# Edge-wise transformer attention: choice of the edge tiles whose value weighting GpSimd takes over from VectorE

A Trainium2 kernel in raw Bass, reviewed for correctness before it was run.

## The reference

~~~python
import numpy as np
import jax
import jax.numpy as jnp
def _softmax(x, axis=-1):
    return jax.nn.softmax(x, axis=axis)
def _gelu(x):
    return jax.nn.gelu(x, approximate=True)
def _silu(x):
    return jax.nn.silu(x)
def _sigmoid(x):
    return jax.nn.sigmoid(x)
def _layernorm(x, axis=-1, eps=1e-5):
    m = jnp.mean(x, axis=axis, keepdims=True)
    v = jnp.var(x, axis=axis, keepdims=True)
    return (x - m) / jnp.sqrt(v + eps)
def _scatter_add(tgt, idx, src, axis=0):
    return tgt.at[idx].add(src)
def _segment_sum(src, seg, n):
    return jax.ops.segment_sum(src, seg, n)
kernel_name = 'mk_adj_seq_d4_adj_128_a8b0b7'
def setup_inputs(seed: int = 0):
    np.random.seed(seed)
    _w = jnp.asarray
    def _rec_inputs():
        import jax
        import jax.numpy as jnp
        _gk = jax.random.key(seed)
        x = -0.0002928 + 1 * jax.random.normal(jax.random.fold_in(_gk, 1), (8, 2048, 128), jnp.float32)
        _w = (1.0 + jnp.arange(2048, dtype=jnp.float32)) ** -0.5
        _w = _w / _w.mean()
        _pij = jnp.clip(0.00390625 * _w[:, None] * _w[None, :], 0.0, 1.0)
        _a = jax.random.uniform(jax.random.fold_in(_gk, 2), (2048, 2048)) < _pij
        _a = jnp.logical_or(_a, jnp.eye(2048, dtype=bool))
        adj = _a.astype(jnp.int32)
        return x, adj
    x, adj = _rec_inputs()
    def _L0_gnn_setup():
        import jax, jax.numpy as jnp
        import numpy as np
        B, K, D = (16, 2048, 128)
        NEG_SLOPE = 0.2
        LN_EPS = 1e-05
        key = jax.random.key(seed)
        k0, k1, k2, k3, k4 = jax.random.split(key, 5)
        x = jax.random.normal(k0, (B, K, D), dtype=jnp.float32)
        adj = jax.random.randint(k1, (K, K), 0, 2, dtype=jnp.int32)
        adj = jnp.maximum(adj, jnp.eye(K, dtype=jnp.int32))
        W = jax.random.normal(k2, (D, D), dtype=jnp.float32) / np.sqrt(D)
        a_src = jax.random.normal(k3, (D,), dtype=jnp.float32) / np.sqrt(2 * D)
        a_dst = jax.random.normal(k4, (D,), dtype=jnp.float32) / np.sqrt(2 * D)
        ln_gamma = jnp.ones((D,), dtype=jnp.float32)
        ln_beta = jnp.zeros((D,), dtype=jnp.float32)
        return {'x': x, 'adj': adj, 'W': W, 'a_src': a_src, 'a_dst': a_dst, 'ln_gamma': ln_gamma, 'ln_beta': ln_beta}
    _L0_gnn_all = _L0_gnn_setup()
    _L0_gnn_in = {k: v for k, v in _L0_gnn_all.items() if k in ('W', 'a_src', 'a_dst', 'ln_gamma', 'ln_beta', )}
    del _L0_gnn_all
    def _L1_gnn_setup():
        import jax, jax.numpy as jnp
        import numpy as np
        IN_DIM = 128
        OUT_DIM = 128
        NUM_HEADS = 8
        HEAD_DIM = OUT_DIM // NUM_HEADS
        FFN_DIM = OUT_DIM * 2
        LN_EPS = 1e-05
        def _layer_norm(x, g, b):
            mu = jnp.mean(x, axis=-1, keepdims=True)
            var = jnp.var(x, axis=-1, keepdims=True)
            return (x - mu) * jax.lax.rsqrt(var + LN_EPS) * g + b
        key = jax.random.key(seed)
        ks = jax.random.split(key, 12)
        B, N = (4, 2048)
        s_in = 1.0 / np.sqrt(IN_DIM)
        s_out = 1.0 / np.sqrt(OUT_DIM)
        s_ffn = 1.0 / np.sqrt(FFN_DIM)
        return {'adj_matrix': jax.random.randint(ks[0], (N, N), 0, 2, dtype=jnp.int32), 'h': jax.random.normal(ks[1], (B, N, IN_DIM), dtype=jnp.float32), 'Wq': jax.random.uniform(ks[2], (IN_DIM, OUT_DIM), jnp.float32, -s_in, s_in), 'Wk': jax.random.uniform(ks[3], (IN_DIM, OUT_DIM), jnp.float32, -s_in, s_in), 'Wv': jax.random.uniform(ks[4], (IN_DIM, OUT_DIM), jnp.float32, -s_in, s_in), 'Wo': jax.random.uniform(ks[5], (OUT_DIM, OUT_DIM), jnp.float32, -s_out, s_out), 'bo': jnp.zeros((OUT_DIM,), jnp.float32), 'ln1_g': jnp.ones((OUT_DIM,), jnp.float32), 'ln1_b': jnp.zeros((OUT_DIM,), jnp.float32), 'W1': jax.random.uniform(ks[6], (OUT_DIM, FFN_DIM), jnp.float32, -s_out, s_out), 'b1': jnp.zeros((FFN_DIM,), jnp.float32), 'W2': jax.random.uniform(ks[7], (FFN_DIM, OUT_DIM), jnp.float32, -s_ffn, s_ffn), 'b2': jnp.zeros((OUT_DIM,), jnp.float32), 'ln2_g': jnp.ones((OUT_DIM,), jnp.float32), 'ln2_b': jnp.zeros((OUT_DIM,), jnp.float32)}
    _L1_gnn_all = _L1_gnn_setup()
    _L1_gnn_in = {k: v for k, v in _L1_gnn_all.items() if k in ('Wq', 'Wk', 'Wv', 'Wo', 'bo', 'ln1_g', 'ln1_b', 'W1', 'b1', 'W2', 'b2', 'ln2_g', 'ln2_b', )}
    del _L1_gnn_all
    def _L2_gnn_setup():
        import jax, jax.numpy as jnp
        import numpy as np
        IN_DIM = 128
        OUT_DIM = 128
        NUM_HEADS = 8
        HEAD_DIM = OUT_DIM // NUM_HEADS
        FFN_DIM = OUT_DIM * 2
        LN_EPS = 1e-05
        def _layer_norm(x, g, b):
            mu = jnp.mean(x, axis=-1, keepdims=True)
            var = jnp.var(x, axis=-1, keepdims=True)
            return (x - mu) * jax.lax.rsqrt(var + LN_EPS) * g + b
        key = jax.random.key(seed)
        ks = jax.random.split(key, 12)
        B, N = (4, 2048)
        s_in = 1.0 / np.sqrt(IN_DIM)
        s_out = 1.0 / np.sqrt(OUT_DIM)
        s_ffn = 1.0 / np.sqrt(FFN_DIM)
        return {'adj_matrix': jax.random.randint(ks[0], (N, N), 0, 2, dtype=jnp.int32), 'h': jax.random.normal(ks[1], (B, N, IN_DIM), dtype=jnp.float32), 'Wq': jax.random.uniform(ks[2], (IN_DIM, OUT_DIM), jnp.float32, -s_in, s_in), 'Wk': jax.random.uniform(ks[3], (IN_DIM, OUT_DIM), jnp.float32, -s_in, s_in), 'Wv': jax.random.uniform(ks[4], (IN_DIM, OUT_DIM), jnp.float32, -s_in, s_in), 'Wo': jax.random.uniform(ks[5], (OUT_DIM, OUT_DIM), jnp.float32, -s_out, s_out), 'bo': jnp.zeros((OUT_DIM,), jnp.float32), 'ln1_g': jnp.ones((OUT_DIM,), jnp.float32), 'ln1_b': jnp.zeros((OUT_DIM,), jnp.float32), 'W1': jax.random.uniform(ks[6], (OUT_DIM, FFN_DIM), jnp.float32, -s_out, s_out), 'b1': jnp.zeros((FFN_DIM,), jnp.float32), 'W2': jax.random.uniform(ks[7], (FFN_DIM, OUT_DIM), jnp.float32, -s_ffn, s_ffn), 'b2': jnp.zeros((OUT_DIM,), jnp.float32), 'ln2_g': jnp.ones((OUT_DIM,), jnp.float32), 'ln2_b': jnp.zeros((OUT_DIM,), jnp.float32)}
    _L2_gnn_all = _L2_gnn_setup()
    _L2_gnn_in = {k: v for k, v in _L2_gnn_all.items() if k in ('Wq', 'Wk', 'Wv', 'Wo', 'bo', 'ln1_g', 'ln1_b', 'W1', 'b1', 'W2', 'b2', 'ln2_g', 'ln2_b', )}
    del _L2_gnn_all
    def _L3_gnn_setup():
        import jax, jax.numpy as jnp
        import numpy as np
        B, K, D = (16, 2048, 128)
        NEG_SLOPE = 0.2
        LN_EPS = 1e-05
        key = jax.random.key(seed)
        k0, k1, k2, k3, k4 = jax.random.split(key, 5)
        x = jax.random.normal(k0, (B, K, D), dtype=jnp.float32)
        adj = jax.random.randint(k1, (K, K), 0, 2, dtype=jnp.int32)
        adj = jnp.maximum(adj, jnp.eye(K, dtype=jnp.int32))
        W = jax.random.normal(k2, (D, D), dtype=jnp.float32) / np.sqrt(D)
        a_src = jax.random.normal(k3, (D,), dtype=jnp.float32) / np.sqrt(2 * D)
        a_dst = jax.random.normal(k4, (D,), dtype=jnp.float32) / np.sqrt(2 * D)
        ln_gamma = jnp.ones((D,), dtype=jnp.float32)
        ln_beta = jnp.zeros((D,), dtype=jnp.float32)
        return {'x': x, 'adj': adj, 'W': W, 'a_src': a_src, 'a_dst': a_dst, 'ln_gamma': ln_gamma, 'ln_beta': ln_beta}
    _L3_gnn_all = _L3_gnn_setup()
    _L3_gnn_in = {k: v for k, v in _L3_gnn_all.items() if k in ('W', 'a_src', 'a_dst', 'ln_gamma', 'ln_beta', )}
    del _L3_gnn_all
    return {
        "x": x,
        "adj": adj,
        "L0_gnn_W": _L0_gnn_in["W"],
        "L0_gnn_a_src": _L0_gnn_in["a_src"],
        "L0_gnn_a_dst": _L0_gnn_in["a_dst"],
        "L0_gnn_ln_gamma": _L0_gnn_in["ln_gamma"],
        "L0_gnn_ln_beta": _L0_gnn_in["ln_beta"],
        "L1_gnn_Wq": _L1_gnn_in["Wq"],
        "L1_gnn_Wk": _L1_gnn_in["Wk"],
        "L1_gnn_Wv": _L1_gnn_in["Wv"],
        "L1_gnn_Wo": _L1_gnn_in["Wo"],
        "L1_gnn_bo": _L1_gnn_in["bo"],
        "L1_gnn_ln1_g": _L1_gnn_in["ln1_g"],
        "L1_gnn_ln1_b": _L1_gnn_in["ln1_b"],
        "L1_gnn_W1": _L1_gnn_in["W1"],
        "L1_gnn_b1": _L1_gnn_in["b1"],
        "L1_gnn_W2": _L1_gnn_in["W2"],
        "L1_gnn_b2": _L1_gnn_in["b2"],
        "L1_gnn_ln2_g": _L1_gnn_in["ln2_g"],
        "L1_gnn_ln2_b": _L1_gnn_in["ln2_b"],
        "L2_gnn_Wq": _L2_gnn_in["Wq"],
        "L2_gnn_Wk": _L2_gnn_in["Wk"],
        "L2_gnn_Wv": _L2_gnn_in["Wv"],
        "L2_gnn_Wo": _L2_gnn_in["Wo"],
        "L2_gnn_bo": _L2_gnn_in["bo"],
        "L2_gnn_ln1_g": _L2_gnn_in["ln1_g"],
        "L2_gnn_ln1_b": _L2_gnn_in["ln1_b"],
        "L2_gnn_W1": _L2_gnn_in["W1"],
        "L2_gnn_b1": _L2_gnn_in["b1"],
        "L2_gnn_W2": _L2_gnn_in["W2"],
        "L2_gnn_b2": _L2_gnn_in["b2"],
        "L2_gnn_ln2_g": _L2_gnn_in["ln2_g"],
        "L2_gnn_ln2_b": _L2_gnn_in["ln2_b"],
        "L3_gnn_W": _L3_gnn_in["W"],
        "L3_gnn_a_src": _L3_gnn_in["a_src"],
        "L3_gnn_a_dst": _L3_gnn_in["a_dst"],
        "L3_gnn_ln_gamma": _L3_gnn_in["ln_gamma"],
        "L3_gnn_ln_beta": _L3_gnn_in["ln_beta"],
    }
def reference(x, adj, L0_gnn_W, L0_gnn_a_src, L0_gnn_a_dst, L0_gnn_ln_gamma, L0_gnn_ln_beta, L1_gnn_Wq, L1_gnn_Wk, L1_gnn_Wv, L1_gnn_Wo, L1_gnn_bo, L1_gnn_ln1_g, L1_gnn_ln1_b, L1_gnn_W1, L1_gnn_b1, L1_gnn_W2, L1_gnn_b2, L1_gnn_ln2_g, L1_gnn_ln2_b, L2_gnn_Wq, L2_gnn_Wk, L2_gnn_Wv, L2_gnn_Wo, L2_gnn_bo, L2_gnn_ln1_g, L2_gnn_ln1_b, L2_gnn_W1, L2_gnn_b1, L2_gnn_W2, L2_gnn_b2, L2_gnn_ln2_g, L2_gnn_ln2_b, L3_gnn_W, L3_gnn_a_src, L3_gnn_a_dst, L3_gnn_ln_gamma, L3_gnn_ln_beta):
    import jax
    import jax.numpy as jnp
    def _L0_gnn_ref(x, adj, W, a_src, a_dst, ln_gamma, ln_beta):
        import jax, jax.numpy as jnp
        import numpy as np
        B, K, D = (16, 2048, 128)
        NEG_SLOPE = 0.2
        LN_EPS = 1e-05
        h = x @ W
        s_i = h @ a_src
        s_j = h @ a_dst
        e = s_i[:, :, None] + s_j[:, None, :]
        e = jnp.where(e >= 0, e, NEG_SLOPE * e)
        e = jnp.where(adj[None, :, :] == 0, -jnp.inf, e)
        att = jax.nn.softmax(e, axis=-1)
        att = jnp.nan_to_num(att, nan=0.0)
        out = jnp.einsum('bij,bjd->bid', att, h)
        y = out + x
        mu = jnp.mean(y, axis=-1, keepdims=True)
        var = jnp.mean((y - mu) ** 2, axis=-1, keepdims=True)
        return ln_gamma * (y - mu) * jax.lax.rsqrt(var + LN_EPS) + ln_beta
    def _L1_gnn_ref(adj_matrix, h, Wq, Wk, Wv, Wo, bo, ln1_g, ln1_b, W1, b1, W2, b2, ln2_g, ln2_b):
        import jax, jax.numpy as jnp
        import numpy as np
        IN_DIM = 128
        OUT_DIM = 128
        NUM_HEADS = 8
        HEAD_DIM = OUT_DIM // NUM_HEADS
        FFN_DIM = OUT_DIM * 2
        LN_EPS = 1e-05
        def _layer_norm(x, g, b):
            mu = jnp.mean(x, axis=-1, keepdims=True)
            var = jnp.var(x, axis=-1, keepdims=True)
            return (x - mu) * jax.lax.rsqrt(var + LN_EPS) * g + b
        B, N, _ = h.shape
        Q = (h @ Wq).reshape(B, N, NUM_HEADS, HEAD_DIM)
        K = (h @ Wk).reshape(B, N, NUM_HEADS, HEAD_DIM)
        V = (h @ Wv).reshape(B, N, NUM_HEADS, HEAD_DIM)
        scores = jnp.einsum('bnhd,bmhd->bhnm', Q, K) / jnp.sqrt(jnp.asarray(HEAD_DIM, jnp.float32))
        mask = (adj_matrix == 0)[None, None, :, :]
        scores = jnp.where(mask, -jnp.inf, scores)
        attn = jax.nn.softmax(scores, axis=-1)
        attn_out = jnp.einsum('bhnm,bmhd->bnhd', attn, V).reshape(B, N, OUT_DIM)
        x = h + (attn_out @ Wo + bo)
        x = _layer_norm(x, ln1_g, ln1_b)
        y = jax.nn.relu(x @ W1 + b1) @ W2 + b2
        x = _layer_norm(x + y, ln2_g, ln2_b)
        return x
    def _L2_gnn_ref(adj_matrix, h, Wq, Wk, Wv, Wo, bo, ln1_g, ln1_b, W1, b1, W2, b2, ln2_g, ln2_b):
        import jax, jax.numpy as jnp
        import numpy as np
        IN_DIM = 128
        OUT_DIM = 128
        NUM_HEADS = 8
        HEAD_DIM = OUT_DIM // NUM_HEADS
        FFN_DIM = OUT_DIM * 2
        LN_EPS = 1e-05
        def _layer_norm(x, g, b):
            mu = jnp.mean(x, axis=-1, keepdims=True)
            var = jnp.var(x, axis=-1, keepdims=True)
            return (x - mu) * jax.lax.rsqrt(var + LN_EPS) * g + b
        B, N, _ = h.shape
        Q = (h @ Wq).reshape(B, N, NUM_HEADS, HEAD_DIM)
        K = (h @ Wk).reshape(B, N, NUM_HEADS, HEAD_DIM)
        V = (h @ Wv).reshape(B, N, NUM_HEADS, HEAD_DIM)
        scores = jnp.einsum('bnhd,bmhd->bhnm', Q, K) / jnp.sqrt(jnp.asarray(HEAD_DIM, jnp.float32))
        mask = (adj_matrix == 0)[None, None, :, :]
        scores = jnp.where(mask, -jnp.inf, scores)
        attn = jax.nn.softmax(scores, axis=-1)
        attn_out = jnp.einsum('bhnm,bmhd->bnhd', attn, V).reshape(B, N, OUT_DIM)
        x = h + (attn_out @ Wo + bo)
        x = _layer_norm(x, ln1_g, ln1_b)
        y = jax.nn.relu(x @ W1 + b1) @ W2 + b2
        x = _layer_norm(x + y, ln2_g, ln2_b)
        return x
    def _L3_gnn_ref(x, adj, W, a_src, a_dst, ln_gamma, ln_beta):
        import jax, jax.numpy as jnp
        import numpy as np
        B, K, D = (16, 2048, 128)
        NEG_SLOPE = 0.2
        LN_EPS = 1e-05
        h = x @ W
        s_i = h @ a_src
        s_j = h @ a_dst
        e = s_i[:, :, None] + s_j[:, None, :]
        e = jnp.where(e >= 0, e, NEG_SLOPE * e)
        e = jnp.where(adj[None, :, :] == 0, -jnp.inf, e)
        att = jax.nn.softmax(e, axis=-1)
        att = jnp.nan_to_num(att, nan=0.0)
        out = jnp.einsum('bij,bjd->bid', att, h)
        y = out + x
        mu = jnp.mean(y, axis=-1, keepdims=True)
        var = jnp.mean((y - mu) ** 2, axis=-1, keepdims=True)
        return ln_gamma * (y - mu) * jax.lax.rsqrt(var + LN_EPS) + ln_beta
    x = _L0_gnn_ref(x, adj, L0_gnn_W, L0_gnn_a_src, L0_gnn_a_dst, L0_gnn_ln_gamma, L0_gnn_ln_beta)
    x = _L1_gnn_ref(adj, x, L1_gnn_Wq, L1_gnn_Wk, L1_gnn_Wv, L1_gnn_Wo, L1_gnn_bo, L1_gnn_ln1_g, L1_gnn_ln1_b, L1_gnn_W1, L1_gnn_b1, L1_gnn_W2, L1_gnn_b2, L1_gnn_ln2_g, L1_gnn_ln2_b)
    x = _L2_gnn_ref(adj, x, L2_gnn_Wq, L2_gnn_Wk, L2_gnn_Wv, L2_gnn_Wo, L2_gnn_bo, L2_gnn_ln1_g, L2_gnn_ln1_b, L2_gnn_W1, L2_gnn_b1, L2_gnn_W2, L2_gnn_b2, L2_gnn_ln2_g, L2_gnn_ln2_b)
    x = _L3_gnn_ref(x, adj, L3_gnn_W, L3_gnn_a_src, L3_gnn_a_dst, L3_gnn_ln_gamma, L3_gnn_ln_beta)
    return x
_drawn_inputs = setup_inputs
def setup_inputs(seed=0):
    import zlib
    import numpy as np
    out = dict(_drawn_inputs(seed))
    spreads = {'L0_gnn_ln_gamma': (1.0, 0.2),
     'L0_gnn_ln_beta': (0.0, 0.1),
     'L1_gnn_bo': (0.0, 0.1),
     'L1_gnn_ln1_g': (1.0, 0.2),
     'L1_gnn_ln1_b': (0.0, 0.1),
     'L1_gnn_b1': (0.0, 0.1),
     'L1_gnn_b2': (0.0, 0.1),
     'L1_gnn_ln2_g': (1.0, 0.2),
     'L1_gnn_ln2_b': (0.0, 0.1),
     'L2_gnn_bo': (0.0, 0.1),
     'L2_gnn_ln1_g': (1.0, 0.2),
     'L2_gnn_ln1_b': (0.0, 0.1),
     'L2_gnn_b1': (0.0, 0.1),
     'L2_gnn_b2': (0.0, 0.1),
     'L2_gnn_ln2_g': (1.0, 0.2),
     'L2_gnn_ln2_b': (0.0, 0.1),
     'L3_gnn_ln_gamma': (1.0, 0.2),
     'L3_gnn_ln_beta': (0.0, 0.1)}
    factors = {}
    for name, (base, spread) in spreads.items():
        noise = np.random.default_rng([zlib.crc32(name.encode()), seed]).standard_normal(out[name].shape)
        drawn = base * np.exp(spread * noise) if base else spread * noise
        out[name] = jnp.asarray(drawn.astype(out[name].dtype))
    for name, factor in factors.items():
        out[name] = (out[name] * factor).astype(out[name].dtype)
    return out
~~~

## The kernel before

This version passed the check below.

Parts that the change does not touch are left out, as marked.

~~~python
import concourse.bass as bass
from concourse import mybir
from contextlib import ExitStack
F32 = mybir.dt.float32
I32 = mybir.dt.int32
BF16 = mybir.dt.bfloat16
ONE_HOT = mybir.dt.uint8
ALU = mybir.AluOpType
ACT = mybir.ActivationFunctionType
AX = mybir.AxisListType
P = 128
B, N, D = 8, 2048, 128
RT = N // P
BD = B * D
HEADS, HD = 8, 16
FFN = 2 * D
FC = FFN // P
CMAX = 11
CREST = 10
EMAX = CMAX * P
BLK = 64
NBLK = N // BLK
COL_OFS, COL_ROW, COL_LOC = NBLK, NBLK + 1, NBLK + 2
TABW = NBLK + 3
ARENA = 33792
APART = 12288
BIG = 1.0e30
TINY = 1.0e-30
SLOPE = 0.2
EPS = 1e-5
KINDS = ("gat", "tf", "tf", "gat")
# ... lines 32 to 44 left out
class Semaphores:
    def __init__(self, nc):
        self.nc, self.made = nc, {}
    def get(self, name):
        if name not in self.made:
            self.made[name] = self.nc.alloc_semaphore(name)
# ... lines 51 to 63 left out
def build(nc, a, out, layers=4):
    ctx = ExitStack()
    with ctx:
        def sb(name, shape, dt=F32):
            return ctx.enter_context(nc.sbuf_tensor(name, shape, dt))
        def ps(name, shape):
            return ctx.enter_context(nc.psum_tensor(name, shape, F32))
        sems = Semaphores(nc)
        sem = sems.get
        xs = nc.dram_tensor("xs", (RT, P, BD), F32).ap()
        ao = nc.dram_tensor("ao", (RT, P, BD), F32).ap()
        qq = nc.dram_tensor("qq", (RT, P, BD), F32).ap()
        si = nc.dram_tensor("si", (RT, P, B), F32).ap()
        kk = nc.dram_tensor("kk", (N, BD), F32).ap()
        vv = nc.dram_tensor("vv", (N, BD), F32).ap()
        sj = nc.dram_tensor("sj", (N, B), F32).ap()
        starts = nc.dram_tensor("starts", (RT, EMAX + P), F32).ap()
# ... lines 81 to 427 left out
def project(nc, sem, carve, bank, pair, w, kind, L, ident, tile_rows, x_rows, qq, kk_by_row, vv_by_row, si, sj_by_row):
# ... lines 429 to 436 left out
    GROUPS = 2 * RT
# ... lines 438 to 553 left out
            if k < 3:
                copy_turned(n + 1, k + 1)
            evacuate(act, act.copy, n, k, evac_a, RT // 2 - 1, False)
    def vector(v):
        def turn(n, k, t, uses, first):
            evacuate(v, v.tensor_copy, n, k, evac_v, uses, first)
        for k in range(4):
            turn(k, k, k // 2, 0, True)
        with v.Fori(1, RT // 2) as i:
            for k in range(4):
                turn(4 * i + k, k, 2 * i + k // 2, i, False)
    return sync, tensor, scalar, vector
def attend(nc, sem, carve, bank, pair, kind, L, neighbour, spread_bits, select_bits, ident,
           starts, qq, kk, vv, si, sj, ao, fits, ones, adj_by_row, tile_rows):
    by_edge = attend_by_edge(nc, sem, carve, bank, pair, kind, L, neighbour, spread_bits, select_bits, ident,
                             starts, qq, kk, vv, si, sj, ao)
    dense = attend_dense(nc, sem, carve, bank, pair, kind, L, ident, qq, kk, vv, si, sj, ao, ones, adj_by_row, tile_rows)
    def either(eng, edge_program, dense_program):
        fit = eng.value_load(fits[0:1, 0:1], min_val=0, max_val=1)
        with eng.If(fit == 1):
            edge_program(eng)
        with eng.Else():
            dense_program(eng)
    with nc.Block() as block:
        @block.gpsimd
        def _(g):
            either(g, by_edge[0], dense[0])
        @block.sync
        def _(sp):
            either(sp, by_edge[1], dense[1])
        @block.tensor
        def _(pe):
            either(pe, by_edge[2], dense[2])
        @block.scalar
        def _(act):
            either(act, by_edge[3], dense[3])
        @block.vector
        def _(v):
            either(v, by_edge[4], dense[4])
def attend_dense(nc, sem, carve, bank, pair, kind, L, ident, qq, kk, vv, si, sj, ao, ones, adj_by_row, tile_rows):
    tf = kind == "tf"
    H = HEADS if tf else 1
    W = D // H
    SCALE = float(HD) ** -0.5 if tf else 1.0
    KT = N // P
    (keys, values, keys_turned, masked, probs, probs_turned, bias, adj_rows, q_tile, q_heads, o_stage, head_mask, top,
     shift, den, q_pair, k_pair) = carve((KT, D), (KT, D), (N,), (N,), (N,), (N,), (N,), (N,), (D,), (HEADS, P), (D,),
                                         (HEADS,), (1,), (1,), (1,), (P,), (N,))
    adj_rows = adj_rows.bitcast(I32)
    new = lambda name: sem(f"{name}{L}")
    made, adj_in, kv_in, bias_made = new("d_made"), new("d_adj_in"), new("d_kv_in"), new("d_bias")
    k_tr, k_copied, q_tr, q_masked = new("d_k_tr"), new("d_k_copied"), new("d_q_tr"), new("d_q_masked")
    scored, read, biased, topped, shifted = new("d_scored"), new("d_read"), new("d_biased"), new("d_topped"), new("d_shifted")
    raised, p_tr, p_copied, summed = new("d_exp"), new("d_p_tr"), new("d_p_copied"), new("d_summed")
    den_step, o_made, o_out = new("d_den"), new("d_o"), new("d_o_out")
    loads = 3 if tf else 3
    def tiles(eng, per_tile, per_batch):
        with eng.Fori(0, RT) as t:
            per_tile(t)
            with eng.Fori(0, B) as b:
                per_batch(t, b, B * t + b)
    nothing = lambda t: None
    def gpsimd(g):
        g.affine_select(out=head_mask, in_=ones[:, 0:HEADS], compare_op=ALU.is_ge, fill=0.0, base=0,
                        pattern=[[-HD, HEADS]], channel_multiplier=1).then_inc(made, 1)
        g.wait_ge(made, 1)
        g.affine_select(out=head_mask, in_=head_mask, compare_op=ALU.is_ge, fill=0.0, base=HD - 1,
                        pattern=[[HD, HEADS]], channel_multiplier=-1)
        g.memset(q_pair[0:2, :], 1.0)
        g.memset(k_pair[0:2, :], 1.0).then_inc(made, 1)
        g.sem_inc(o_made, 1)
        g.sem_inc(p_copied, 1)
        g.sem_inc(raised, 1)
        g.sem_inc(o_out, 16)
    def sync(sp):
        sp.wait_ge(made, 2)
        def per_tile(t):
            sp.wait_ge(o_made, H * B * t + 1)
            for src, lo, hi in zip(tile_rows(adj_by_row, t), (0, 1), (1, P)):
                sp.dma_start(adj_rows[lo:hi, :], src.rearrange("r q n -> (r q) n")).then_inc(adj_in, 16)
        def per_batch(t, b, m):
            sp.wait_ge(o_made, H * m + 1)
            cols = bass.ds(b * D, D)
            by_tile = lambda x: x.rearrange("(k p) n -> p k n", p=P)
            sp.dma_start(values, by_tile(vv)[:, :, cols]).then_inc(kv_in, 16)
            if tf:
                sp.dma_start(keys, by_tile(kk)[:, :, cols]).then_inc(kv_in, 16)
                sp.dma_start(q_tile, qq[bass.ds(t, 1), :, cols].rearrange("r q n -> (r q) n")).then_inc(kv_in, 16)
            else:
                sp.dma_start(k_pair[1:2, :], sj.rearrange("n b -> b n")[bass.ds(b, 1), :], allow_slow_non_contiguous=True
                             ).then_inc(kv_in, 16)
                sp.dma_start(q_pair[0:1, :], si.rearrange("r q b -> r b q")[bass.ds(t, 1), bass.ds(b, 1), :].rearrange("r b q -> (r b) q"),
                             allow_slow_non_contiguous=True).then_inc(kv_in, 16)
            sp.wait_ge(o_made, H * (m + 1) + 1)
            sp.dma_start(ao[bass.ds(t, 1), :, cols].rearrange("r q n -> (r q) n"), o_stage).then_inc(o_out, 16)
        tiles(sp, per_tile, per_batch)
        sp.wait_ge(o_out, 16 * RT * B + 16)
    def tensor(pe):
        def per_batch(t, b, m):
            hold(pe, kv_in, 16 * loads * (m + 1))
            if tf:
                hold(pe, p_copied, 2 * H * m + 1)
                for k in range(KT):
                    tr = pe.transpose(bank[k // 4][:, (k % 4) * P:(k % 4 + 1) * P], keys[:, k, :], ident[:])
                tr.then_inc(k_tr, 1)
                pe.transpose(bank[5][:, 0:P], q_tile, ident[:]).then_inc(q_tr, 1)
            for h in range(H):
                n = H * m + h
                if tf:
                    pe.wait_ge(k_copied, 2 * m + 2)
                    pe.wait_ge(q_masked, m + 1)
                hold(pe, p_copied, 2 * n + 1)
                for k in range(4):
                    if tf:
                        mm = pe.matmul(bank[k], q_heads[:, h, :], keys_turned[:, k * 512:(k + 1) * 512], start=True, stop=True)
                    else:
                        mm = pe.matmul(bank[k], q_pair[0:2, :], k_pair[0:2, k * 512:(k + 1) * 512], start=True, stop=True)
                mm.then_inc(scored, 1)
                hold(pe, raised, n + 2)
                for k in range(KT):
                    tr = pe.transpose(bank[k // 4][:, (k % 4) * P:(k % 4 + 1) * P], probs[:, k * P:(k + 1) * P], ident[:])
                tr.then_inc(p_tr, 1)
                pe.wait_ge(o_made, n + 1)
                hold(pe, p_copied, 2 * n + 3)
                for k in range(KT):
                    mm = pe.matmul(bank[4][:, 0:W], probs_turned[:, k * P:(k + 1) * P], values[:, k, h * W:(h + 1) * W],
                                   start=(k == 0), stop=(k == KT - 1))
                mm.then_inc(summed, 1)
        tiles(pe, nothing, per_batch)
    def scalar(act):
        def per_batch(t, b, m):
            if tf:
                act.wait_ge(k_tr, m + 1)
                for k in range(2):
                    act.copy(keys_turned[:, k * 1024:(k + 1) * 1024], pair[k][:]).then_inc(k_copied, 1)
            for h in range(H):
                n = H * m + h
                if not tf:
                    act.wait_ge(scored, n + 1)
                    for k in range(2):
                        act.copy(masked[:, k * 1024:(k + 1) * 1024], pair[k][:]).then_inc(read, 1)
                act.wait_ge(shifted, n + 1)
                act.wait_ge(o_made, n + 1)
                act.activation(probs, masked, ACT.Exp, bias=shift, scale=SCALE, accum_out=den).then_inc(raised, 1)
                act.wait_ge(p_tr, n + 1)
                for k in range(2):
                    act.copy(probs_turned[:, k * 1024:(k + 1) * 1024], pair[k][:]).then_inc(p_copied, 1)
        tiles(act, nothing, per_batch)
    def vector(v):
        v.wait_ge(made, 2)
        def per_tile(t):
            v.wait_ge(adj_in, 32 * t + 32)
            v.wait_ge(o_made, H * B * t + 1)
            v.tensor_scalar(bias, adj_rows, 0, -BIG, ALU.is_equal, ALU.mult).then_inc(bias_made, 1)
            hold(v, bias_made, t + 1)
        def per_batch(t, b, m):
            if tf:
                v.wait_ge(q_tr, m + 1)
                v.tensor_tensor(q_heads, bank[5][:, 0:P].rearrange("p (a q) -> p a q", a=1).broadcast_to([P, HEADS, P]),
                                head_mask.rearrange("p (h a) -> p h a", a=1).broadcast_to([P, HEADS, P]), ALU.mult
                                ).then_inc(q_masked, 1)
            for h in range(H):
                n = H * m + h
                if tf:
                    v.wait_ge(scored, n + 1)
                    v.wait_ge(raised, n + 1)
                    for k in range(2):
                        cols = slice(k * 1024, (k + 1) * 1024)
                        v.tensor_tensor(masked[:, cols], pair[k][:], bias[:, cols], ALU.add).then_inc(biased, 1)
                    v.wait_ge(biased, 2 * n + 2)
                else:
                    v.wait_ge(read, 2 * n + 2)
                    v.scalar_tensor_tensor(masked, masked, SLOPE, masked, ALU.mult, ALU.max).then_inc(biased, 1)
                    v.wait_ge(biased, 2 * n + 1)
                    v.tensor_tensor(masked, masked, bias, ALU.add).then_inc(biased, 1)
                    v.wait_ge(biased, 2 * n + 2)
                v.tensor_reduce(top, masked, AX.X, ALU.max).then_inc(topped, 1)
                v.wait_ge(topped, n + 1)
                v.tensor_scalar(shift, top, -BIG / 2, -SCALE, ALU.max, ALU.mult).then_inc(shifted, 1)
                v.wait_ge(raised, n + 2)
                v.tensor_scalar(den, den, TINY, None, ALU.max).then_inc(den_step, 1)
                v.wait_ge(den_step, 2 * n + 1)
                v.reciprocal(den, den).then_inc(den_step, 1)
                v.wait_ge(den_step, 2 * n + 2)
                v.wait_ge(summed, n + 1)
                if h == 0:
                    v.wait_ge(o_out, 16 * m + 16)
                v.tensor_scalar(o_stage[:, h * W:(h + 1) * W], bank[4][:, 0:W], den, None, ALU.mult).then_inc(o_made, 1)
        tiles(v, per_tile, per_batch)
    return gpsimd, sync, tensor, scalar, vector
def attend_by_edge(nc, sem, carve, bank, pair, kind, L, neighbour, spread_bits, select_bits, ident,
                   starts, qq, kk, vv, si, sj, ao):
    tf = kind == "tf"
    G = B * HEADS if tf else B
    W = BD // G
    SCALE = float(HD) ** -0.5 if tf else 1.0
    K_RING, V_RING = (5, 5) if tf else (0, 10)
    WEIGHTED = 5
    LATE = 2 if tf else 3
    Q_PARTS = 3
    BY_POOL = (1, 4, 7) if tf else ()
    CHUNK = CMAX - CREST // 2
    (q_tile, q_parts, k_ring, v_ring, prod, weighted_v, o_stage, spread, select, score, row_start, turned, row_max, prob, den,
     idx_k, idx_v, sj_edge, raw) = carve(
        (1 if tf else 2, BD), (2, Q_PARTS, BD // 2 if tf else 1), (max(K_RING, 1), BD if tf else 1), (V_RING, BD), (2, BD if tf else 1), (WEIGHTED, BD), (2, BD), (2, CHUNK, P // 2 if tf else P), (2, CHUNK, P), (CMAX, G),
        (EMAX + P,), (EMAX,), (EMAX,), (2, CMAX, G), (G,), (2, CMAX), (2, CMAX), (2, CMAX, 1 if tf else G), (CMAX, B))
    if tf:
        q_parts, spread = q_parts.bitcast(BF16), spread.bitcast(BF16)
    idx_k, idx_v = idx_k.bitcast(I32), idx_v.bitcast(I32)
    new = lambda name: sem(f"{name}{L}")
    q_in = [new("q_in0_"), new("q_in1_")]
    k_landed = [new(f"k_landed{r}_") for r in range(K_RING)]
    v_landed = [new(f"v_landed{r}_") for r in range(V_RING)]
    sj_in = [new("sj_in0_"), new("sj_in1_")]
    q_high, q_rest, q_mid, q_split = new("q_high"), new("q_rest"), new("q_mid"), new("q_split")
    start_in, idx_k_made, idx_v_made = new("start_in"), new("idx_k_made"), new("idx_v_made")
    spread_made, spread_q, prod_made, score_made = new("spread_made"), new("spread_q"), new("prod_made"), new("score_made")
    raw_made = new("raw_made")
    tp_full, tp_read = new("tp_full"), new("tp_read")
    scan_fwd, scan_back, shifted, prob_ready = new("scan_fwd"), new("scan_back"), new("shifted"), new("prob_ready")
    select_made, weighed_v, weighed_g, summed = new("select_made"), new("weighed_v"), new("weighed_g"), new("summed")
    den_step, o_ready, o_out = new("den_step"), new("o_ready"), [new("o_out0_"), new("o_out1_")]
    zero = lambda t: isinstance(t, int) and t == 0
    g0 = first_edge_tile
    GROUP_S, GROUP_P = 4, 8
    sums_at = lambda par: pair[2] if tf else pair[1 + par]
    den_at = lambda par: bank[7][:, 0:G] if tf else bank[(1, 7)[par]][:, 0:G]
    def has(t, lag=0):
        return not isinstance(t, int) or 0 <= t - lag < RT
    def cut(t):
        return CHUNK if zero(t) else CREST // 2
    def slot_of(t, c, ring):
        if zero(t):
            return c % ring, c // ring
        return (CMAX + c) % ring, (CREST // ring) * (t - 1) + (CMAX + c) // ring
    def weighed(t, c):
        by_pool = sum(x <= c for x in BY_POOL)
        if c in BY_POOL:
            return weighed_g, len(BY_POOL) * t + by_pool
        before = 0 if zero(t) else CMAX - CREST + (CREST - len(BY_POOL)) * t
        return weighed_v, before + c + 1 - by_pool
    def hold_weighed(eng, t, c):
        hold(eng, *weighed(t, c))
    def hold_all_weighed(eng, t):
        last = edge_tiles(t) - 1
        assert last not in BY_POOL
        hold_weighed(eng, t, last)
        if BY_POOL:
            hold_weighed(eng, t, BY_POOL[-1])
    def weigh(eng, t, c, par, done):
        slot, (v_slot, used) = slot_of(t, c, WEIGHTED)[0], slot_of(t, c, V_RING)
        if c == 0 or c == min(BY_POOL, default=0):
            eng.wait_ge(tp_read, turn_of_probs(t, 1))
        if not (zero(t) and c < WEIGHTED):
            eng.wait_ge(summed, g0(t) + c - WEIGHTED + 1)
        eng.wait_ge(v_landed[v_slot], 16 * used + 16)
        eng.tensor_tensor(weighted_v[:, slot, :].rearrange("p (g w) -> p g w", w=W),
                          v_ring[:, v_slot, :].rearrange("p (g w) -> p g w", w=W),
                          prob[:, par, c, :].rearrange("p (g a) -> p g a", a=1).broadcast_to([P, G, W]), ALU.mult
                          ).then_inc(done, 1)
    def steps(eng, step):
        for t in range(6):
            step(t, t % 2, t // 2)
        with eng.Fori(3, RT // 2 - 1) as i:
            step(2 * i, 0, i)
            step(2 * i + 1, 1, i)
        for t in range(RT - 2, RT + LATE):
            step(t, t % 2, t // 2)
    def turn_of_scores(t, k):
        return 5 * t + 1 + k
    def turn_of_probs(t, m):
        return 5 * t + 4 + m
    def width(t):
        return max(edge_tiles(t) if has(t) else 0, edge_tiles(t - 2) if has(t, 2) else 0)
    def gpsimd(g):
        def step(t, par, half):
            where = lambda idx, c: bass.IndirectOffsetOnAxis(ap=idx[:, par, c:c + 1], axis=0)
            if has(t):
                if has(t, 2):
                    if tf:
                        hold(g, prod_made, g0(t - 1))
                    else:
                        hold(g, raw_made, t - 1)
                g.tensor_copy(idx_k[:, par:par + 1, :], neighbour[:, bass.ds(t, 1), :]).then_inc(idx_k_made, 1)
                hold(g, idx_k_made, t + 1)
            if has(t, 2):
                if has(t, 4):
                    hold_all_weighed(g, t - 4)
                g.tensor_copy(idx_v[:, par:par + 1, :], neighbour[:, bass.ds(t - 2, 1), :]).then_inc(idx_v_made, 1)
                hold(g, idx_v_made, t - 1)
            for c in range(width(t)):
                if tf and has(t, -1) and c == 3:
                    rest(t + 1, 1 - par)
                if tf and has(t, -1) and c == 6:
                    low(t + 1, 1 - par)
                if has(t) and c < edge_tiles(t):
                    if tf:
                        slot, _ = slot_of(t, c, K_RING)
                        if not (zero(t) and c < K_RING):
                            hold(g, prod_made, g0(t) + c - K_RING + 1)
                        g.indirect_dma_start(out=k_ring[:, slot, :], out_offset=None, in_=kk, in_offset=where(idx_k, c)
                                             ).then_inc(k_landed[slot], 16)
                    else:
                        g.indirect_dma_start(out=sj_edge[:, par, c, :], out_offset=None, in_=sj, in_offset=where(idx_k, c)
                                             ).then_inc(sj_in[par], 16)
                if has(t, 2) and c < edge_tiles(t - 2):
                    u = t - 2
                    slot, _ = slot_of(u, c, V_RING)
                    if c >= V_RING:
                        hold_weighed(g, u, c - V_RING)
                    elif not zero(u):
                        hold_weighed(g, u - 1, c - V_RING + edge_tiles(u - 1))
                    g.indirect_dma_start(out=v_ring[:, slot, :], out_offset=None, in_=vv, in_offset=where(idx_v, c)
                                         ).then_inc(v_landed[slot], 16)
                if has(t, 2) and c - 2 in BY_POOL:
                    weigh(g, t - 2, c - 2, par, weighed_g)
        def rest(t, par):
            g.wait_ge(q_high, t + 1)
            g.tensor_tensor(q_tile[:, 0, :], q_tile[:, 0, :], q_parts[:, par, 0, :], ALU.subtract).then_inc(q_rest, 1)
        def low(t, par):
            g.wait_ge(q_mid, t + 1)
            g.tensor_tensor(q_parts[:, par, 2, :], q_tile[:, 0, :], q_parts[:, par, 1, :], ALU.subtract).then_inc(q_split, 1)
        if tf:
            rest(0, 0)
            low(0, 0)
        steps(g, step)
    def sync(sp):
        def load_q(t, par):
            dst, src = (q_tile[:, 0, :], qq) if tf else (q_tile[:, par, 0:B], si)
            sp.dma_start(dst, src[bass.ds(t, 1)].rearrange("r q n -> (r q) n")).then_inc(q_in[0 if tf else par], 16)
        def store(t, par):
            sp.wait_ge(o_ready, t + 1)
            sp.dma_start(ao[bass.ds(t, 1)].rearrange("r q n -> (r q) n"), o_stage[:, par, :]).then_inc(o_out[par], 16)
        def step(t, par, half):
            if has(t, -1):
                if tf:
                    sp.wait_ge(q_split, t + 1)
                elif has(t, 1):
                    sp.wait_ge(spread_q, g0(t))
                load_q(t + 1, 1 - par)
            if has(t, LATE + 1):
                store(t - LATE - 1, (par + LATE + 1) % 2)
            if has(t):
                if has(t, 1):
                    sp.wait_ge(scan_back, t)
                sp.dma_start(row_start[0:G, :], starts[bass.ds(t, 1), :].broadcast_to([G, EMAX + P])).then_inc(start_in, 16)
        load_q(0, 0)
        steps(sp, step)
        store(RT - 1, 1)
        for s in range(2):
            sp.wait_ge(o_out[s], 16 * (RT // 2))
    def tensor(pe):
        def turn_scores(t, k):
            lo, hi = k * GROUP_S, min((k + 1) * GROUP_S, edge_tiles(t))
            pe.wait_ge(score_made, g0(t) + hi if tf else t + 1)
            if not (zero(t) and k == 0):
                hold(pe, tp_read, turn_of_scores(t, k) - 1)
            for c in range(lo, hi):
                tr = pe.transpose(bank[6][0:G, (c - lo) * P:(c - lo + 1) * P], score[:, c, :], ident[:])
            tr.then_inc(tp_full, 1)
        def turn_probs(t, m):
            lo, hi = m * GROUP_P, min((m + 1) * GROUP_P, edge_tiles(t))
            pe.wait_ge(prob_ready, t + 1)
            hold(pe, tp_read, turn_of_probs(t, m) - 1)
            for c in range(lo, hi):
                tr = pe.transpose(bank[6][:, (c - lo) * G:(c - lo + 1) * G], turned[0:G, c * P:(c + 1) * P], ident[0:G, 0:G])
            tr.then_inc(tp_full, 1)
        def spread_queries(t, c, par, half):
            h = int(c >= cut(t))
            if c == 0:
                if tf:
                    pe.wait_ge(q_split, t + 1)
                else:
                    pe.wait_ge(q_in[par], 16 * half + 16)
            if c in (0, cut(t)):
                pe.wait_ge(spread_made, 2 * t + h + 1)
            lhs = spread[:, h, c - h * cut(t), :]
            if tf:
                slot = slot_of(t, c, 2)[0]
                if not (zero(t) and c < 2):
                    pe.wait_ge(prod_made, g0(t) + c - 1)
                for k in range(2):
                    for part in range(Q_PARTS):
                        mm = pe.matmul(pair[slot][:, k * 512:(k + 1) * 512], lhs, q_parts[:, par, part, k * 512:(k + 1) * 512],
                                       start=(part == 0), stop=(part == Q_PARTS - 1))
                mm.then_inc(spread_q, 1)
            else:
                if c == 0 and has(t, 1):
                    pe.wait_ge(raw_made, t)
                pe.matmul(bank[0][:, c * B:(c + 1) * B], lhs, q_tile[:, par, 0:B], start=True, stop=True).then_inc(spread_q, 1)
        def sum_values(t, c, par):
            h = int(c >= cut(t))
            if c == 0 and has(t, LATE - 1):
                pe.wait_ge(o_ready, t - LATE + 2)
            if c in (0, cut(t)):
                pe.wait_ge(select_made, 2 * t + h + 1)
            pe.wait_ge(*weighed(t, c))
            slot = slot_of(t, c, WEIGHTED)[0]
            lhs = select[:, h, c - h * cut(t), :]
            ends = dict(start=(c == 0), stop=(c == edge_tiles(t) - 1))
            for k in range(2):
# ... lines 955 to 1026 left out
    def vector(v):
# ... lines 1028 to 1041 left out
        def scores_gat(t, par, half):
            C = edge_tiles(t)
# ... lines 1044 to 1053 left out
        def shift_1(t):
            E = edge_tiles(t) * P
# ... lines 1056 to 1061 left out
        def shift_2(t):
            E = edge_tiles(t) * P
# ... lines 1064 to 1067 left out
        def shift_3(t):
            E = edge_tiles(t) * P
# ... lines 1070 to 1083 left out
        def step(t, par, half):
            if tf:
                if has(t, 2):
                    weigh(v, t - 2, 0, par, weighed_v)
                for c in range(CMAX):
                    if has(t) and c < edge_tiles(t):
                        product(t, c)
                    if has(t, 2) and c + 1 < edge_tiles(t - 2) and c + 1 not in BY_POOL:
                        weigh(v, t - 2, c + 1, par, weighed_v)
                    if has(t) and c < edge_tiles(t):
# ... lines 1094 to 1214 left out
def post_tf(nc, sem, carve, bank, w, L, ident, eps_col, x_rows, ao, y_rows):
    GW = 4 * D
    GROUPS = 2 * RT
# ... lines 1218 to 1449 left out
_INS = ['x', 'adj'] + [f'L{L}_gnn_{n}' for L in (0, 3) for n in ('W', 'a_src', 'a_dst', 'ln_gamma', 'ln_beta')] + \
       [f'L{L}_gnn_{n}' for L in (1, 2) for n in ('Wq', 'Wk', 'Wv', 'Wo', 'bo', 'ln1_g', 'ln1_b', 'W1', 'b1', 'W2', 'b2',
                                                  'ln2_g', 'ln2_b')]
def kernel(**inputs):
# ... lines 1454 to 1459 left out
    for name in _INS:
        x = _np.ascontiguousarray(inputs[name])
        arrays[f"in_{name}_dram"] = x
        args[name] = nc.dram_tensor(f"in_{name}_dram", x.shape, _mybir.dt.from_np(x.dtype), kind="ExternalInput").ap()
    out = nc.dram_tensor("out_0_dram", (B, N, D), _mybir.dt.float32, kind="ExternalOutput").ap()
# ... lines 1465 to 1468 left out
~~~

## The change

The edge path of the transformer layers multiplies each gathered value tile by its attention probabilities, and splits that work between VectorE and GpSimd. The change moves GpSimd's share from edge tiles 1, 4 and 7 of each row tile to tiles 2, 5 and 8, keeping three per row tile evenly spaced. GpSimd then starts its first weighting a little later, after more of its gathers have been issued. All counts and waits derive from `BY_POOL`, so the rest of the schedule follows.

~~~diff
--- before.py
+++ after.py
@@ -750,9 +750,9 @@
     K_RING, V_RING = (5, 5) if tf else (0, 10)
     WEIGHTED = 5
     LATE = 2 if tf else 3
     Q_PARTS = 3
-    BY_POOL = (1, 4, 7) if tf else ()
+    BY_POOL = (2, 5, 8) if tf else ()
     CHUNK = CMAX - CREST // 2
     (q_tile, q_parts, k_ring, v_ring, prod, weighted_v, o_stage, spread, select, score, row_start, turned, row_max, prob, den,
      idx_k, idx_v, sj_edge, raw) = carve(
         (1 if tf else 2, BD), (2, Q_PARTS, BD // 2 if tf else 1), (max(K_RING, 1), BD if tf else 1), (V_RING, BD), (2, BD if tf else 1), (WEIGHTED, BD), (2, BD), (2, CHUNK, P // 2 if tf else P), (2, CHUNK, P), (CMAX, G),
~~~

## The check

The check is the build for the chip, then a run in the instruction-level simulator with its race detector on. The run must end, and the outputs must be finite and agree with the reference within bounds. The ways it can end:

A. it passes
B. a data race: two accesses to the same memory (SBUF, PSUM or DRAM) that nothing orders, a PSUM bank conflict among them
C. a semaphore race: a wait that different increments can meet, or an increment or clear that is not ordered with a wait and can change what the wait sees
D. deadlock or hang: instructions wait on each other for ever, whether the build finds the cycle, the simulator stops, or the run times out
E. NaN or inf turns up in an output or on the way
F. wrong values: finite, but they differ from the reference by more than the check allows
G. a read of memory that was never written or still holds another tile's data, or an access out of bounds
H. the build refuses the kernel: no space, an operand or instruction that the hardware rules do not allow, or a check of the builder such as low-precision accumulation
I. the chip stops the program with an error

## The review, before the run

Only `BY_POOL` changes, and only for `tf`. The GAT layers keep `()`, and the dense path does not use it. The review follows everything derived from `BY_POOL` in `attend_by_edge`, assuming `fits` selects the edge path. The 11/10 tile budget looks sized for these inputs.

**Count formulas.** `weighed(t, c)` gives GpSimd tiles the value `len(BY_POOL) * t + by_pool`, so three increments of `weighed_g` per row tile. VectorE gets 8 for row tile 0 and 7 for each later one, and `1 + 7t` matches. `hold_all_weighed` asserts that the last tile (10 or 9) is not in `BY_POOL`, which holds. The `tp_read` wait moves with `min(BY_POOL)` to c = 2, so GpSimd still waits before its first read of `prob`.

**Does VectorE skip what GpSimd takes?** Yes: `c + 1 not in BY_POOL` skips 2, 5 and 8.

**Does GpSimd execute all three?** This place deserves the least trust. GpSimd weighs inside `for c in range(width(t))`, under `if has(t, 2) and c - 2 in BY_POOL`. The lag of two means tiles 2, 5 and 8 are weighed at c = 4, 7 and 10. `width(t)` is the larger of `edge_tiles(t)` and `edge_tiles(t - 2)`. From `slot_of` and `weighed`, row tile 0 has CMAX = 11 edge tiles and every other has CREST = 10.
- At t = 2, width is 11 because u = t - 2 is row tile 0. c = 10 exists, and tile 8 is weighed.
- From t = 3 on, width is 10 and c stops at 9. `weigh(g, u, 8, ...)` is never issued for u >= 1.

The old set used c = 3, 6 and 9, which just fitted. Nothing after the loop drains the leftover tile.

**Semaphore totals.** `weighed_g` rises by 3 for u = 0 and by 2 for each of the other 15 row tiles, 33 in all. `sum_values(15, 8)` needs 48, so the layer cannot finish.

**Where it stops.** `sum_values(1, 8)` waits for 6 when GpSimd has made 5. The only possible sixth increment is `weigh(g, 2, 2)` in step 4. At c = 4 of that step GpSimd first holds `prod_made` at `g0(4)`, which means every product of row tile 3. If TensorE places any `spread_queries(3, ...)` behind that sum, the cycle closes there. The omitted TensorE step decides this.

Even if that wait is met late, GpSimd blocks itself. At t = 6, c = 2, the gather of u = 4 calls `hold_weighed(g, u - 1, c - V_RING + edge_tiles(u - 1))`, which is `weighed(3, 2)`, value 10. GpSimd has made 3 + 2 + 2 + 2 = 9. The next increment is its own `weigh(g, 4, 2)` at c = 4, behind this wait in program order. No other engine increments `weighed_g`.

**Race before the stop?** Missing increments make each remaining wait later, so `v_ring` and `prob` reuse stays ordered. If `sum_values(1, 8)` got through, it would read `weighted_v` slot 4, which still holds (1, 3). That write is ordered by an earlier wait, and the overwrite by (2, 3) waits on `summed`. The result would be a stale value, not a race, and the run ends before any comparison.

**Semaphore race.** `weighed_g` has a single incrementing engine, so its increments are ordered.

**Build, shapes, PSUM.** Tile shapes, carve sizes and banks are unchanged, and all slot indices stay in range. The moved work is an SBUF-only `tensor_tensor`, which GpSimd already ran for other tiles.

**Numerics.** The multiply is unchanged and only its engine differs. Nothing new can produce NaN.

Chances: A 3%, B 2%, C 1%, D 91%, E 0.5%, F 1.5%, G 0.5%, H 0.4%, I 0.1%.

Forecast: D

## The result

The version deadlocked.

~~~text
DeadlockException: Deadlock detected!
simulate(): machine quiescent with 24 timeline(s) still parked — deadlock:
  core 0 I-10437: parked on SemWait { wait: SyncWait { sync_type: semaphore, id: 135, ant_name: Some("summed1"), wait_mode: sem_ge_imm, wait_value: Some(21), wait_reg: None }, receive_overhead_ns: 11 }
  core 0 I-6239: parked on SemWait { wait: SyncWait { sync_type: semaphore, id: 114, ant_name: Some("q_high1"), wait_mode: sem_ge_imm, wait_value: Some(6), wait_reg: None }, receive_overhead_ns: 35 }
  core 0 I-6241: parked on DeviceAcquire { device: Engine { engine: Pool, component: WAIT_STAGE }, role: OTHER, parts: DeviceParts { mask: 65535, mode: 0 } }
  core 0 I-7304: parked on SemWait { wait: SyncWait { sync_type: semaphore, id: 137, ant_name: Some("o_ready1"), wait_mode: sem_ge_imm, wait_value: Some(2), wait_reg: None }, receive_overhead_ns: 0 }
  core 0 I-7959: parked on DeviceAcquire { device: Engine { engine: PE, component: WAIT_STAGE }, role: OTHER, parts: DeviceParts { mask: 65535, mode: 0 } }
  core 0 I-7959: parked on SemWait { wait: SyncWait { sync_type: semaphore, id: 134, ant_name: Some("weighed_g1"), wait_mode: sem_ge_imm, wait_value: Some(6), wait_reg: None }, receive_overhead_ns: 29 }
  core 0 I-7960: parked on DeviceAcquire { device: Engine { engine: PE, component: WAIT_STAGE }, role: OTHER, parts: DeviceParts { mask: 65535, mode: 0 } }
  core 0 I-7961: parked on DeviceAcquire { device: Engine { engine: PE, component: WAIT_STAGE }, role: OTHER, parts: DeviceParts { mask: 65535, mode: 0 } }
  core 0 I-7964: parked on DeviceAcquire { device: Engine { engine: PE, component: WAIT_STAGE }, role: OTHER, parts: DeviceParts { mask: 65535, mode: 0 } }
  core 0 I-9724: parked on SemWait { wait: SyncWait { sync_type: semaphore, id: 126, ant_name: Some("tp_full1"), wait_mode: sem_ge_imm, wait_value: Some(17), wait_reg: None }, receive_overhead_ns: 8 }
  core 0 I-9726: parked on DeviceAcquire { device: Engine { engine: Activation, component: WAIT_STAGE }, role: OTHER, parts: DeviceParts { mask: 65535, mode: 0 } }
  core 0 I-9728: parked on DeviceAcquire { device: Engine { engine: Activation, component: WAIT_STAGE }, role: OTHER, parts: DeviceParts { mask: 65535, mode: 0 } }
  core 0 I-9730: parked on DeviceAcquire { device: Engine { engine: Activation, component: WAIT_STAGE }, role: OTHER, parts: DeviceParts { mask: 65535, mode: 0 } }
  core 0 I-9732: parked on DeviceAcquire { device: Engine { engine: Activation, component: WAIT_STAGE }, role: OTHER, parts: DeviceParts { mask: 65535, mode: 0 } }
[cut]
~~~

## The repair

A later version passed the same check. Against the failing version:

~~~diff
--- before.py
+++ after.py
@@ -745,19 +745,19 @@
                    starts, qq, kk, vv, si, sj, ao):
     tf = kind == "tf"
     G = B * HEADS if tf else B
     W = BD // G
     SCALE = float(HD) ** -0.5 if tf else 1.0
     K_RING, V_RING = (5, 5) if tf else (0, 10)
     WEIGHTED = 5
     LATE = 2 if tf else 3
     Q_PARTS = 3
-    BY_POOL = (2, 5, 8) if tf else ()
+    BY_POOL = (4, 7) if tf else ()
     CHUNK = CMAX - CREST // 2
     (q_tile, q_parts, k_ring, v_ring, prod, weighted_v, o_stage, spread, select, score, row_start, turned, row_max, prob, den,
      idx_k, idx_v, sj_edge, raw) = carve(
         (1 if tf else 2, BD), (2, Q_PARTS, BD // 2 if tf else 1), (max(K_RING, 1), BD if tf else 1), (V_RING, BD), (2, BD if tf else 1), (WEIGHTED, BD), (2, BD), (2, CHUNK, P // 2 if tf else P), (2, CHUNK, P), (CMAX, G),
         (EMAX + P,), (EMAX,), (EMAX,), (2, CMAX, G), (G,), (2, CMAX), (2, CMAX), (2, CMAX, 1 if tf else G), (CMAX, B))
     if tf:
         q_parts, spread = q_parts.bitcast(BF16), spread.bitcast(BF16)
     idx_k, idx_v = idx_k.bitcast(I32), idx_v.bitcast(I32)
     new = lambda name: sem(f"{name}{L}")
~~~

## Why

The cause is the pairing of `BY_POOL = (2, 5, 8) if tf else ()` with GpSimd's loop. GpSimd weighs a tile two trips after its gather: `for c in range(width(t)):` contains `if has(t, 2) and c - 2 in BY_POOL:`. Tiles 2, 5 and 8 therefore need trips c = 4, 7 and 10.

`edge_tiles` is left out, but `slot_of` and `weighed` count `CMAX` = 11 tiles for row tile 0 and `CREST` = 10 for every other one. In step 2 `width` is 11, because row tile 0 is the one being weighed, so c = 10 exists. From step 3 on it is 10 and c ends at 9. Tile 8 of row tile 1 and of every later row tile is weighed by nobody: VectorE skips it through `c + 1 not in BY_POOL`.

The counts do not know this. `weighed` returns `len(BY_POOL) * t + by_pool`, which is 3 · 1 + 3 = 6 for tile (1, 8). GpSimd has made 3 increments for row tile 0 and 2 for row tile 1, so 5. The report shows TensorE parked on `weighed_g1` at 6, which is `pe.wait_ge(*weighed(t, c))` in `sum_values(1, 8)`.

In GpSimd's program the next increment is `weigh(g, 2, 2)`, at c = 4 of step 4. Several waits stand before it. Two of them, both at c = 3 of that step, matter here.
- `rest(5)` waits `q_high` at 6. This matches the parked `q_high1` wait.
- The gather of value tile (2, 3) comes after the key gather of (4, 3) and its `prod_made` hold. With `V_RING` = 5 it calls `hold_weighed` on row tile 1, tile 3 - 5 + 10 = 8, which is `weighed_g` at 6.

The second wait cannot be met if `hold`, whose body is left out, blocks like a wait. Only GpSimd increments `weighed_g`, and its sixth increment stands behind this hold in its own program. The printed code therefore blocks GpSimd without help from another engine. The report shows it stopped earlier in the same trip, at `rest(5)`.

The other semaphore waits in the printed part of the report follow from TensorE's stop.
- `tp_full1` at 17 is `turn_of_scores(3, 1)`, 5 · 3 + 1 + 1. Only TensorE makes it, so it must stand behind the stalled sum.
- `o_ready1` at 2 fits `store(1, ...)` on the sync engine in step 4.
- `summed1` at 21 needs every sum of row tiles 0 and 1. VectorE's weighting of (2, 4) also waits for 21, but it would first have to pass 20 for (2, 3), and 20 needs the stalled sum. This wait therefore lies in lines left out, probably where row tile 1's output is evacuated.

The producer of the sixth `q_high` also lies in left-out lines. Which engine it runs on, and so how the cycle through `rest(5)` closes, is not settled. The sync engine issues the load for row tile 5 before `store(1, ...)`, so that load itself has been issued.

The repair is the one line `BY_POOL = (4, 7) if tf else ()`. Its tiles are weighed at c = 6 and c = 9, and both trips exist at width 10. Every row tile then gives two increments, matching `len(BY_POOL) * t + by_pool`, and VectorE takes the rest: 9 for row tile 0 and 8 for each later one, matching the formula. This cures the fault, since every increment that a wait on `weighed_g` counts is now issued.

Removing tile 8 is the part that matters. Going from three tiles to two is not needed for it, because `(1, 4, 7)` passed. Running a trailing trip after the loop so that `(2, 5, 8)` completes is another possible cure; it was not run.

## On a chip

A chip would hang too: the missing increments belong to the program, and no engine can supply them. This rests on the code and on the Trainium skill's "Debugging Trainium Hangs", which lists an unsatisfiable set of semaphore waits as a cause of kernel hangs; it was not run on a chip.

## The review in hindsight

The forecast was right. The step that decided it was the trip count: "From t = 3 on, width is 10 and c stops at 9. `weigh(g, u, 8, ...)` is never issued for u >= 1." The predicted wait, `sum_values(1, 8)` at 6 against 5 increments, is the one in the report.

The proof that GpSimd blocks itself contains an error. The review wrote that in step 6 at c = 2 the hold is "`weighed(3, 2)`, value 10". That uses the GAT ring depth of 10. The line `K_RING, V_RING = (5, 5) if tf else (0, 10)` gives 5 here, so that hold is on tile (3, 7), which belongs to VectorE.

With 5, the self-block falls in step 4 at c = 3, on tile (1, 8) at 6. The review's total of 33 increments against 48 had already shown that the layer cannot finish. The right depth would also have shown, if `hold` blocks, where GpSimd must stop at the latest, without "The omitted TensorE step decides this." The review also passed over `rest(5)` at c = 3, the wait at which GpSimd actually stood. It named the later `prod_made` hold at c = 4 instead.

## What to carry to other kernels

When a loop does an item's work some trips after the item appears, check that the last index plus the lag is still below the shortest trip count, or that trips after the loop drain the rest. Here 7 + 2 fits ten trips and 8 + 2 does not, while the longer first row tile still runs complete. Count formulas built from the length of a set assume that every member is executed, so compare them with the increments the loops actually issue, row tile by row tile. When ring depths depend on the layer kind, put in the numbers of the kind under review.
